# A change to a kernel

A Trainium2 kernel in Tile. Each change is traced through the code before it is run; then its result is given, and at the end why.

## The inputs

From the reference program:

~~~python
kernel_name = 'mk_adj_resnorm_d2_adj_64_948a06'
~~~

The reference program's inputs, by name, type and shape:

~~~text
x: float32 [128, 128, 64]
adj: float32 [128, 128, 128]
L0_gnn_W1: float32 [128, 192]
L0_gnn_b1: float32 [192]
L0_gnn_W2: float32 [192, 64]
L0_gnn_b2: float32 [64]
L1_gnn_W1: float32 [64, 64]
L1_gnn_b1: float32 [64]
L1_gnn_W2: float32 [64, 64]
L1_gnn_b2: float32 [64]
L1_gnn_W_ih: float32 [192, 64]
L1_gnn_b_ih: float32 [192]
L1_gnn_W_hh: float32 [192, 64]
L1_gnn_b_hh: float32 [192]
~~~

## The kernel

This version passes the check below.

~~~python
from contextlib import ExitStack
import concourse.bass as bass
import concourse.tile as tile
from concourse import mybir
from concourse.masks import make_identity, make_upper_triangular
from concourse._compat import with_exitstack
F32 = mybir.dt.float32
BF16 = mybir.dt.bfloat16
I32 = mybir.dt.int32
AF = mybir.ActivationFunctionType
ALU = mybir.AluOpType
AX = mybir.AxisListType
N = 128
F = 64
H = 192
HC = 96
G = 4
W0 = 15
W1 = 6
C = 6
BIGR = 2.0 ** 23
EPS = 1e-5
@with_exitstack
def adj_resnorm_kernel(
    ctx: ExitStack,
    tc: tile.TileContext,
    x: bass.AP,
    xT: bass.AP,
    adjT: bass.AP,
    w1: bass.AP,
    b1: bass.AP,
    w2: bass.AP,
    b2: bass.AP,
    g_w1: bass.AP,
    g_b1: bass.AP,
    g_w2: bass.AP,
    g_b2: bass.AP,
    w_ihT: bass.AP,
    b_ih: bass.AP,
    w_hhT: bass.AP,
    b_hh: bass.AP,
    out: bass.AP,
):
    nc = tc.nc
    NB = x.shape[1]
    ng = NB // G
    const = ctx.enter_context(tc.tile_pool(name="const", bufs=1))
    ident = const.tile([N, N], F32, name="ident")
    make_identity(nc, ident)
    ident_h = const.tile([N, N], BF16, name="ident_h")
    nc.vector.tensor_copy(ident_h, ident)
    upper = const.tile([N, N], F32, name="upper")
    make_upper_triangular(nc, upper)
    incl = const.tile([N, N], BF16, name="incl")
    nc.vector.tensor_copy(incl, upper)
    strict = const.tile([N, N], BF16, name="strict")
    nc.vector.tensor_sub(strict, upper, ident)
    strict_w = const.tile([N, N], BF16, name="strict_w")
    nc.vector.tensor_scalar_mul(strict_w, strict, -float(W1))
    ones_h = const.tile([N, N], BF16, name="ones_h")
    nc.vector.memset(ones_h, 1.0)
    ones = const.tile([1, N], F32, name="ones")
    nc.vector.memset(ones, 1.0)
    nhalf = const.tile([N, G], F32, name="nhalf")
    nc.gpsimd.memset(nhalf, -0.5)
    nseg_all = const.tile([N, NB], BF16, name="nseg_all")
    wb = const.tile([F, H], F32, name="wb")
    nc.sync.dma_start(wb, w1[F : 2 * F, :])
    wa = const.tile([F, H], F32, name="wa")
    nc.sync.dma_start(wa, w1[0:F, :])
    wuv = const.tile([F + 1, 2 * H], F32, name="wuv")
    nc.vector.memset(wuv[F : F + 1, :], 0.0)
    nc.sync.dma_start(wuv[F : F + 1, 0:H], b1.rearrange("(o h) -> o h", o=1))
    nc.vector.tensor_add(wuv[0:F, 0:H], wa, wb)
    nc.vector.tensor_scalar_mul(wuv[0:F, H : 2 * H], wb, -1.0)
    w2c = const.tile([HC, 2, F], F32, name="w2c")
    for c in range(2):
        nc.sync.dma_start(w2c[:, c, :], w2[c * HC : (c + 1) * HC, :])
    nc.vector.tensor_scalar_mul(w2c, w2c, 0.5)
    def row(name, src, n):
        t = const.tile([1, n], F32, name=name)
        nc.sync.dma_start(t, src.rearrange("(o n) -> o n", o=1))
        return t
    b2bc = const.tile([N, F], F32, name="b2bc")
    iota = const.tile([N, N], BF16, name="iota")
    with tc.tile_pool(name="ps_c", bufs=1, space=bass.MemoryType.PSUM) as ps_c:
        b2row = row("b2row", b2, F)
        b2ps = ps_c.tile([N, F], F32, name="b2ps")
        nc.tensor.matmul(b2ps, ones, b2row, start=True, stop=True)
        nc.vector.tensor_copy(b2bc, b2ps)
        ips = ps_c.tile([N, N], F32, name="ips")
        nc.tensor.matmul(ips, ones_h, strict, start=True, stop=True)
        nc.vector.tensor_copy(iota, ips)
    gw1 = const.tile([F, F], F32, name="gw1")
    nc.sync.dma_start(gw1, g_w1)
    gb1 = const.tile([F, 1], F32, name="gb1")
    nc.sync.dma_start(gb1, g_b1.rearrange("(h o) -> h o", o=1))
    gw2 = const.tile([F + 1, F], F32, name="gw2")
    nc.sync.dma_start(gw2[0:F], g_w2)
    nc.sync.dma_start(gw2[F : F + 1], g_b2.rearrange("(o n) -> o n", o=1))
    wcat = const.tile([128, 256], F32, name="wcat")
    nc.vector.memset(wcat, 0.0)
    nc.sync.dma_start(wcat[0:F, 0:128], w_hhT[:, 0:128])
    nc.sync.dma_start(wcat[0:F, 192:256], w_hhT[:, 128:H])
    nc.sync.dma_start(wcat[F:128, 0:H], w_ihT)
    bi = row("bi", b_ih, H)
    bh = row("bh", b_hh, H)
    bcat = const.tile([1, 256], F32, name="bcat")
    nc.vector.tensor_add(bcat[:, 0:128], bi[:, 0:128], bh[:, 0:128])
    nc.vector.tensor_copy(bcat[:, 128:H], bi[:, 128:H])
    nc.vector.tensor_copy(bcat[:, H:256], bh[:, 128:H])
    bias3 = const.tile([N, 2, 256], BF16, name="bias3")
    nc.vector.memset(bias3, 0.0)
    rest = bcat
    for c in range(3):
        piece = const.tile([1, 256], BF16, name=f"piece{c}")
        nc.vector.tensor_copy(piece, rest)
        for i in range(2):
            nc.sync.dma_start(bias3[c : c + 1, i, :], piece)
        if c < 2:
            left = const.tile([1, 256], F32, name=f"left{c}")
            nc.vector.tensor_sub(left, rest, piece)
            rest = left
    def wide(t, n, w=F):
        return t.rearrange("p (g o) -> p g o", o=1).to_broadcast([N, n, w])
    def tail_steps(s, work, ps_w, n, store):
        name = s["name"]
        def layernorm(y, tag, into):
            stats = work.tile([N, n, 6], F32, tag="st" + tag, name=f"stats{tag}_{name}")
            mv = work.tile([N, n, 2], F32, tag="mv" + tag, name=f"mv{tag}_{name}")
            for i in range(n):
                nc.vector.bn_stats(stats[:, i, :], y[:, i, :])
            for i in range(n):
                nc.vector.bn_aggr(mv[:, i, :], stats[:, i, :])
            ve = work.tile([N, n], F32, tag="ve" + tag, name=f"ve{tag}_{name}")
            nc.gpsimd.tensor_scalar(ve, mv[:, :, 1], EPS, None, ALU.add)
            rs = work.tile([N, n], F32, tag="rs" + tag, name=f"rs{tag}_{name}")
            nc.gpsimd.tensor_tensor(rs, ve, nhalf[:, 0:n], ALU.pow)
            yc = work.tile([N, n, F], F32, tag="yc" + tag, name=f"yc{tag}_{name}")
            nc.gpsimd.tensor_tensor(yc, y, mv[:, :, 0:1].to_broadcast([N, n, F]), ALU.subtract)
            nc.gpsimd.tensor_tensor(into, yc, wide(rs, n), ALU.mult)
        def residual0():
            t3 = work.tile([N, n, F], F32, tag="t3", name=f"t3_{name}")
            nc.gpsimd.tensor_tensor(
                t3, b2bc.rearrange("p (o f) -> p o f", o=1).to_broadcast([N, n, F]), wide(s["deg"], n), ALU.mult
            )
            s["t4"] = work.tile([N, n, F], F32, tag="t4", name=f"t4_{name}")
            nc.gpsimd.tensor_tensor(s["t4"], t3, s["x"], ALU.add)
        def second():
            p = ps_w.tile([N, n, F], F32, tag="w", name=f"pw{name}")
            for i in range(n):
                for c in range(2):
                    nc.tensor.matmul(p[:, i, :], s["hmT"][:, i, c, :], w2c[:, c, :], start=c == 0, stop=c == 1)
            y = work.tile([N, n, F], F32, tag="y0", name=f"y0_{name}")
            nc.vector.tensor_add(y, p, s["t4"])
            s["y0"] = y
        def norm0():
            s["x1"] = work.tile([N, n, F], F32, tag="x1", name=f"x1_{name}")
            layernorm(s["y0"], "0", s["x1"])
        def turn():
            s["cat"] = work.tile([128, n, N], F32, tag="cat", name=f"cat{name}")
            p = ps_w.tile([F, n, N], F32, tag="w", name=f"pt{name}")
            for i in range(n):
                nc.tensor.transpose(p[:, i, :], s["x1"][:, i, :], ident)
            nc.scalar.copy(s["cat"][0:F], p)
        def message1():
            p = ps_w.tile([F, n, N], F32, tag="w", name=f"pm{name}")
            nc.tensor.matmul(p, gw1, s["cat"][0:F], start=True, stop=True)
            nc.scalar.activation(s["m1"][0:F], p, AF.Relu, bias=gb1)
        def message2():
            p = ps_w.tile([N, n, F], F32, tag="w", name=f"pn{name}")
            for i in range(n):
                nc.tensor.matmul(p[:, i, :], s["m1"][:, i, :], gw2, start=True, stop=True)
            s["m2"] = work.tile([N, n, F], F32, tag="m2", name=f"m2_{name}")
            nc.scalar.activation(s["m2"], p, AF.Relu)
        def message3():
            p = ps_w.tile([F, n, N], F32, tag="w", name=f"pa{name}")
            for i in range(n):
                nc.tensor.matmul(p[:, i, :], s["m2"][:, i, :], s["adjT"][:, i, :], start=True, stop=True)
            nc.scalar.activation(s["cat"][F:128], p, AF.Relu)
        def gates(i0, i1):
            def step():
                if i0 == 0:
                    s["n"] = work.tile([N, n, F], F32, tag="n", name=f"n_{name}")
                    s["rz"] = work.tile([N, n, 128], F32, tag="rz", name=f"rz{name}")
                m = i1 - i0
                p = ps_w.tile([N, m, 256], F32, tag="w", name=f"pg{name}")
                nc.tensor.matmul(p, ones_h, bias3[:, 0:m, :], start=True, stop=False)
                for i in range(m):
                    nc.tensor.matmul(p[:, i, :], s["cat"][:, i0 + i, :], wcat, start=False, stop=i == m - 1)
                nc.scalar.activation(s["rz"][:, i0:i1], p[:, :, 0:128], AF.Sigmoid)
                t = work.tile([N, m, F], F32, tag="rh", name=f"rh{name}")
                nc.vector.tensor_mul(t, s["rz"][:, i0:i1, 0:F], p[:, :, 192:256])
                nc.vector.tensor_add(s["n"][:, i0:i1], p[:, :, 128:192], t)
            return step
        def update():
            t = work.tile([N, n, F], F32, tag="tn", name=f"tn{name}")
            nc.scalar.activation(t, s["n"], AF.Tanh)
            a = work.tile([N, n, F], F32, tag="ua", name=f"ua{name}")
            nc.gpsimd.tensor_tensor(a, s["x1"], t, ALU.subtract)
            b = work.tile([N, n, F], F32, tag="ub", name=f"ub{name}")
            nc.gpsimd.tensor_tensor(b, a, s["rz"][:, :, F:128], ALU.mult)
            c = work.tile([N, n, F], F32, tag="uc", name=f"uc{name}")
            nc.gpsimd.tensor_tensor(c, b, t, ALU.add)
            y = work.tile([N, n, F], F32, tag="y1", name=f"y1_{name}")
            nc.gpsimd.tensor_tensor(y, c, s["x1"], ALU.add)
            s["y1"] = y
        def norm1():
            o = work.tile([N, n, F], F32, tag="o", name=f"o_{name}")
            layernorm(s["y1"], "1", o)
            store(o)
        gs = [gates(i, min(i + 2, n)) for i in range(0, n, 2)]
        return [residual0, second, norm0, turn, message1, message2, message3] + gs + [update, norm1]
    with ExitStack() as fast:
        loads = fast.enter_context(tc.tile_pool(name="loads", bufs=3))
        prep = fast.enter_context(tc.tile_pool(name="prep", bufs=2))
        main = fast.enter_context(tc.tile_pool(name="main", bufs=2))
        work = fast.enter_context(tc.tile_pool(name="work", bufs=2))
        ps_g = fast.enter_context(tc.tile_pool(name="ps_g", bufs=2, space=bass.MemoryType.PSUM))
        ps_w = fast.enter_context(tc.tile_pool(name="ps_w", bufs=2, space=bass.MemoryType.PSUM))
        def with_ones(name):
            t = loads.tile([F + 1, G, N], F32, tag=name, name=name, bufs=1)
            nc.gpsimd.memset(t[F : F + 1], 1.0)
            return t
        xTs = [with_ones(f"xT{i}") for i in range(3)]
        m1s = [with_ones(f"m1_{i}") for i in range(2)]
        zeros = loads.tile([N, 512], BF16, name="zeros", bufs=1)
        nc.vector.memset(zeros, 0.0)
        for i in range(2):
            p = ps_g.tile([N, 3, 512], F32, tag="g", name="pv")
            for c in range(3):
                nc.tensor.matmul(p[:, c, :], ones_h, zeros, start=True, stop=True)
        def load(s):
            g = s["g"]
            gs = slice(g * G, (g + 1) * G)
            s["adjT"] = loads.tile([N, G, N], F32, tag="adjT", name=f"adjT{g}")
            nc.sync.dma_start(s["adjT"], adjT[:, gs, :])
            s["xT"] = xTs[g % 3]
            nc.sync.dma_start(s["xT"][0:F], xT[:, gs, :])
            s["x"] = loads.tile([N, G, F], F32, tag="x", name=f"x{g}")
            nc.sync.dma_start(s["x"], x[:, gs, :])
            s["m1"] = m1s[g % 2]
        def prep_steps(s):
            g = s["g"]
            def masks():
                s["maskT"] = prep.tile([N, G, N], BF16, tag="maskT", name=f"maskT{g}")
                nc.gpsimd.tensor_scalar(s["maskT"], s["adjT"], 0.0, None, ALU.is_gt)
            def ranks():
                p = ps_w.tile([N, G, N], F32, tag="w", name=f"pc{g}")
                nc.tensor.matmul(p, incl, s["maskT"], start=True, stop=True)
                s["rankT"] = prep.tile([N, G, N], BF16, tag="rankT", name=f"rankT{g}")
                nc.vector.tensor_mul(s["rankT"], p, s["maskT"])
            def degrees():
                p = ps_w.tile([N, G], F32, tag="w", name=f"pd{g}")
                for i in range(G):
                    nc.tensor.matmul(p[:, i : i + 1], s["maskT"][:, i, :], ones_h[:, 0:1], start=True, stop=True)
                s["deg"] = prep.tile([N, G], F32, tag="deg", name=f"deg{g}", bufs=3)
                nc.scalar.copy(s["deg"], p)
            def counts():
                ov = prep.tile([N, G], F32, tag="ov", name=f"ov{g}")
                nc.gpsimd.tensor_scalar(ov, s["deg"], -float(W0), 0.0, ALU.add, ALU.max)
                up = prep.tile([N, G], F32, tag="up", name=f"up{g}")
                nc.gpsimd.tensor_scalar(up, ov, 1.0 / W1, (W1 - 1) / (2.0 * W1), ALU.mult, ALU.add)
                rnd = prep.tile([N, G], F32, tag="rnd", name=f"rnd{g}")
                nc.gpsimd.tensor_scalar(rnd, up, BIGR, None, ALU.add)
                s["nseg"] = nseg_all[:, g * G : (g + 1) * G]
                nc.gpsimd.tensor_scalar(s["nseg"], rnd, BIGR, None, ALU.subtract)
                s["wseg"] = prep.tile([N, G], BF16, tag="wseg", name=f"wseg{g}")
                nc.gpsimd.tensor_scalar(s["wseg"], s["nseg"], float(W1), None, ALU.mult)
                tot = prep.tile([N, G], F32, tag="tot", name=f"tot{g}")
                nc.gpsimd.tensor_scalar(tot, s["wseg"], float(W0), None, ALU.add)
                s["tot"] = tot
                npad = prep.tile([N, G], F32, tag="npad", name=f"npad{g}")
                nc.gpsimd.tensor_tensor(npad, tot, s["deg"], ALU.subtract)
                s["less"] = prep.tile([N, G], F32, tag="less", name=f"less{g}")
                nc.gpsimd.tensor_tensor(s["less"], s["deg"], npad, ALU.subtract)
            def offsets():
                p = ps_w.tile([N, 2, G], F32, tag="w", name=f"po{g}")
                for c, m in enumerate((strict, incl)):
                    nc.tensor.matmul(p[:, c, :], m, s["nseg"], start=True, stop=True)
                s["off"] = prep.tile([N, 2, G], BF16, tag="off", name=f"off{g}")
                nc.scalar.copy(s["off"], p)
            def turned():
                p = ps_w.tile([N, G, N], BF16, tag="w", name=f"pr{g}")
                for i in range(G):
                    nc.tensor.transpose(p[:, i, :], s["rankT"][:, i, :], ident_h)
                s["rank"] = prep.tile([N, G, N], BF16, tag="rank", name=f"rank{g}")
                nc.scalar.copy(s["rank"], p)
            def rows():
                sides = []
                for c in range(2):
                    t = prep.tile([N, G, N], BF16, tag=f"side{c}", name=f"side{c}_{g}")
                    nc.vector.tensor_tensor(
                        t,
                        iota.rearrange("p (o n) -> p o n", o=1).to_broadcast([N, G, N]),
                        s["off"][:, c, :].rearrange("p (g o) -> p g o", o=1).to_broadcast([N, G, N]),
                        ALU.is_ge,
                    )
                    sides.append(t)
                s["past"] = sides[1]
                s["own"] = prep.tile([N, G, N], BF16, tag="own", name=f"own{g}")
                nc.vector.tensor_sub(s["own"], sides[0], sides[1])
            def owners():
                p = ps_w.tile([N, G, N], BF16, tag="w", name=f"pq{g}")
                for i in range(G):
                    nc.tensor.transpose(p[:, i, :], s["own"][:, i, :], ident_h)
                s["ownT"] = prep.tile([N, G, N], F32, tag="ownT", name=f"ownT{g}")
                nc.scalar.copy(s["ownT"], p)
            def places():
                p = ps_w.tile([N, G, N], F32, tag="w", name=f"ps{g}")
                nc.tensor.matmul(
                    p, ones_h, strict_w.rearrange("p (o n) -> p o n", o=1).to_broadcast([N, G, N]), start=True, stop=False
                )
                for i in range(G):
                    nc.tensor.matmul(
                        p[:, i, :], s["wseg"][:, i : i + 1].to_broadcast([N, N]), s["past"][:, i, :], start=False, stop=False
                    )
                    nc.tensor.matmul(p[:, i, :], s["rank"][:, i, :], s["own"][:, i, :], start=False, stop=i == G - 1)
                s["place"] = prep.tile([N, G, N], BF16, tag="place", name=f"place{g}")
                nc.scalar.copy(s["place"], p)
            def picks(name, n, src, first, i0, i1):
                def step():
                    if i0 == 0:
                        s[name] = prep.tile([N, n, G, N], BF16, tag=name, name=f"{name}_{g}")
                    for i in range(i0, i1):
                        nc.vector.tensor_scalar(s[name][:, i], s[src], float(first + i), None, ALU.is_equal)
                return step
            def values(i):
                def step():
                    if i == 0:
                        s["u"] = prep.tile([N, G, H], F32, tag="u", name=f"u{g}")
                        for c in range(3):
                            s[f"b{c}"] = prep.tile([N, G, 2 * H], BF16, tag=f"b{c}", name=f"b{c}_{g}")
                    p = ps_w.tile([N, 2 * H], F32, tag="w", name=f"pu{g}")
                    nc.tensor.matmul(p, s["xT"][:, i, :], wuv, start=True, stop=True)
                    nc.scalar.copy(s["b0"][:, i, :], p)
                    nc.scalar.copy(s["u"][:, i, :], p[:, 0:H])
                    r = prep.tile([N, 2 * H], F32, tag="r", name=f"r{g}")
                    nc.vector.tensor_sub(r, p, s["b0"][:, i, :])
                    nc.scalar.copy(s["b1"][:, i, :], r)
                    nc.gpsimd.tensor_tensor(s["b2"][:, i, :], r, s["b1"][:, i, :], ALU.subtract)
                return step
            return [
                masks, ranks, values(0), degrees, counts, values(1), offsets, turned, values(2), rows, places,
                picks("pick0", W0, "rankT", 1, 0, 5), owners, picks("pick0", W0, "rankT", 1, 5, 10), values(3),
                picks("pick0", W0, "rankT", 1, 10, W0), picks("pick1", W1, "place", W0 + 1, 0, 3),
                picks("pick1", W1, "place", W0 + 1, 3, W1),
            ]
        stretches = [(0, 0, C), (0, C, 2 * C), (0, 2 * C, W0), (1, 0, W1)]
        def view(p, m):
            if m == C:
                return p[:, :, 0 : 2 * H].rearrange("p c (b h) -> p c b h", b=2)
            return p[:, 0:m, 0:H].rearrange("p c (b h) -> p c b h", b=1)
        def seed(s, i, k):
            t, a, b = stretches[k]
            p = ps_g.tile([N, 3, 512], F32, tag="g", name="pv")
            v = view(p, b - a)
            src = s["us"] if t else s["u"][:, i, :]
            nc.scalar.copy(v, src.rearrange("p (c b h) -> p c b h", c=1, b=1).to_broadcast(list(v.shape)))
            return p
        def before(s, i):
            g = s["g"]
            p = ps_w.tile([N, H], F32, tag="w", name=f"pz{g}")
            for c in range(3):
                nc.tensor.matmul(p, s["own"][:, i, :], s[f"b{c}"][:, i, 0:H], start=c == 0, stop=c == 2)
            s["us"] = main.tile([N, H], F32, tag="us", name=f"us{g}")
            nc.scalar.copy(s["us"], p)
            most = main.tile([N, H], F32, tag="most", name=f"most{g}")
            nc.scalar.activation(most, s["u"][:, i, :], AF.Copy, scale=s["tot"][:, i : i + 1])
            nc.vector.scalar_tensor_tensor(
                out=s["part"][:, 3, :], in0=s["u"][:, i, :], scalar=s["less"][:, i : i + 1], in1=most,
                op0=ALU.mult, op1=ALU.min,
            )
        def slots(s, i, k, p):
            t, a, b = stretches[k]
            g = s["g"]
            if k == 0:
                s["part"] = main.tile([N, 4, H], F32, tag="part", name=f"part{g}")
            pick = s[f"pick{t}"]
            v = view(p, b - a)
            for j in range(a, b):
                q = (j - a) // v.shape[2], (j - a) % v.shape[2]
                for c in range(3):
                    nc.tensor.matmul(
                        v[:, q[0], q[1], :], pick[:, j, i, :], s[f"b{c}"][:, i, H : 2 * H],
                        start=False, stop=c == 2, skip_group_check=True,
                    )
            if t:
                s["part1"] = main.tile([N, H], F32, tag="part1", name=f"part1_{g}")
            nc.vector.tensor_reduce(
                s["part1"] if t else s["part"][:, k, :], v.rearrange("p c b h -> p h c b"), AX.XY, ALU.add,
                apply_absolute_value=True,
            )
            if k == 0:
                before(s, i)
            if k == 2:
                f = s["part"]
                nc.gpsimd.tensor_tensor(f[:, 0:2], f[:, 0:2], f[:, 2:4], ALU.add)
                nc.gpsimd.tensor_tensor(f[:, 0], f[:, 0], f[:, 1], ALU.add)
        def sums(s, i, part, part1):
            g = s["g"]
            if i == 0:
                s["hmT"] = main.tile([HC, G, 2, N], F32, tag="hmT", name=f"hmT{g}")
            p = ps_w.tile([HC, 2, N], F32, tag="w", name=f"ph{g}")
            for c in range(2):
                cs = slice(c * HC, (c + 1) * HC)
                vs = slice(H + c * HC, H + (c + 1) * HC)
                nc.tensor.matmul(p[:, c, :], part[:, 0, cs], ident, start=True, stop=False)
                nc.tensor.matmul(p[:, c, :], part1[:, cs], s["ownT"][:, i, :], start=False, stop=False)
                for b in range(3):
                    nc.tensor.matmul(p[:, c, :], s[f"b{b}"][:, i, vs], s["maskT"][:, i, :], start=False, stop=b == 2)
            nc.scalar.copy(s["hmT"][:, i], p)
        states = [{"g": g, "name": str(g)} for g in range(ng)]
        def storer(g):
            return lambda o: nc.sync.dma_start(out[:, g * G : (g + 1) * G, :], o)
        load(states[0])
        if ng > 1:
            load(states[1])
        for st in prep_steps(states[0]):
            st()
        todo = [(g, i, k) for g in range(ng) for i in range(G) for k in range(len(stretches))]
        ahead = seed(states[0], 0, 0)
        pend = None
        at = 0
        per = G * len(stretches)
        for g in range(ng):
            s = states[g]
            first, second = [], []
            if g > 0:
                first = tail_steps(states[g - 1], work, ps_w, G, storer(g - 1))
            if g + 2 < ng:
                second.append(lambda g=g: load(states[g + 2]))
            if g + 1 < ng:
                second += prep_steps(states[g + 1])
            side = [second.pop(0)] if second else []
            while first or second:
                if len(second) * (per + 1) >= len(first) * (per + 1) and second:
                    side.append(second.pop(0))
                if first:
                    side.append(first.pop(0))
            n = 0
            for i in range(G):
                for k in range(len(stretches)):
                    p = ahead
                    at += 1
                    ahead = seed(states[todo[at][0]], todo[at][1], todo[at][2]) if at < len(todo) and k + 1 else None
                    slots(s, i, k, p)
                    if k == 1 and pend:
                        sums(*pend)
                        pend = None
                    if k == len(stretches) - 1:
                        pend = (s, i, s["part"], s["part1"])
                    if i == 0 and k == 0:
                        continue
                    while n < len(side) and (n + 1) * (per - 1) <= (i * len(stretches) + k) * (len(side) + 1):
                        side[n]()
                        n += 1
            for st in side[n:]:
                st()
            if g > 0:
                states[g - 1].clear()
        sums(*pend)
        for st in tail_steps(states[ng - 1], work, ps_w, G, storer(ng - 1)):
            st()
    with ExitStack() as slow:
        one = slow.enter_context(tc.tile_pool(name="one", bufs=1))
        ps_o = slow.enter_context(tc.tile_pool(name="ps_o", bufs=1, space=bass.MemoryType.PSUM))
        pt = ps_o.tile([1, NB], F32, name="pt")
        nc.tensor.matmul(pt, ones_h[:, 0:1], nseg_all, start=True, stop=True)
        most = one.tile([1, 1], F32, name="most")
        nc.vector.tensor_reduce(most, pt, AX.X, ALU.max)
        most_i = one.tile([1, 1], I32, name="most_i")
        nc.vector.tensor_copy(most_i, most)
        flag = nc.values_load(most_i, min_val=0, max_val=N * N)
        with tc.If(flag > N):
            with tc.For_i(0, NB, 1) as b:
                s = {"name": "d"}
                bs = bass.ds(b, 1)
                s["adjT"] = one.tile([N, 1, N], F32, name="d_adjT")
                nc.sync.dma_start(s["adjT"], adjT[:, bs, :])
                s["x"] = one.tile([N, 1, F], F32, name="d_x")
                nc.sync.dma_start(s["x"], x[:, bs, :])
                dxT = one.tile([F + 1, 1, N], F32, name="d_xT")
                nc.sync.dma_start(dxT[0:F], xT[:, bs, :])
                nc.gpsimd.memset(dxT[F : F + 1], 1.0)
                maskT = one.tile([N, N], BF16, name="d_maskT")
                nc.vector.tensor_scalar(maskT, s["adjT"][:, 0, :], 0.0, None, ALU.is_gt)
                pm = ps_o.tile([N, N], BF16, tag="m", name="d_pm")
                nc.tensor.transpose(pm, maskT, ident_h)
                mask = one.tile([N, N], BF16, name="d_mask")
                nc.vector.tensor_copy(mask, pm)
                s["deg"] = one.tile([N, 1], F32, name="d_deg")
                nc.vector.tensor_reduce(s["deg"], mask, AX.X, ALU.add)
                pd = ps_o.tile([HC, N], F32, tag="d", name="d_pd")
                nc.tensor.matmul(pd, ones_h[:, 0:HC], maskT, start=True, stop=True)
                degb = one.tile([HC, N], F32, name="d_degb")
                nc.vector.tensor_copy(degb, pd)
                u, nu, v, acc = [], [], [], []
                for c in range(2):
                    for what, at in ((u, c * HC), (v, H + c * HC)):
                        p = ps_o.tile([HC, N], F32, tag="d", name="d_p")
                        nc.tensor.matmul(p, wuv[:, at : at + HC], dxT[:, 0, :], start=True, stop=True)
                        t = one.tile([HC, N], F32, name=f"d_uv{at}")
                        nc.vector.tensor_copy(t, p)
                        what.append(t)
                    t = one.tile([HC, N], F32, name=f"d_nu{c}")
                    nc.vector.tensor_scalar_mul(t, u[c], -1.0)
                    nu.append(t)
                    acc.append(one.tile([HC, N], F32, name=f"d_acc{c}"))
                for j in range(N):
                    m = ps_o.tile([HC, N], F32, tag="j", name="d_m", bufs=3)
                    nc.tensor.matmul(m, ident_h[:, j : j + 1].to_broadcast([N, HC]), mask, start=True, stop=True)
                    for c in range(2):
                        o = one.tile([HC, N], F32, tag="junk", name="d_junk", bufs=2)
                        nc.vector.scalar_tensor_tensor(
                            out=o, in0=v[c], scalar=nu[c][:, j : j + 1], in1=m,
                            op0=ALU.max, op1=ALU.mult, accum_out=acc[c][:, j : j + 1],
                        )
                hmT = one.tile([HC, 1, 2, N], F32, name="d_hmT")
                for c in range(2):
                    t = one.tile([HC, N], F32, tag="nd", name="d_nd")
                    nc.vector.tensor_mul(t, u[c], degb)
                    nc.vector.tensor_add(t, t, acc[c])
                    nc.vector.tensor_scalar_mul(hmT[:, 0, c, :], t, 2.0)
                s["hmT"] = hmT
                s["m1"] = one.tile([F + 1, 1, N], F32, name="d_m1")
                nc.gpsimd.memset(s["m1"][F : F + 1], 1.0)
                for st in tail_steps(s, one, ps_o, 1, lambda o: nc.sync.dma_start(out[:, bs, :], o)):
                    st()
def kernel(**inputs):
    import numpy as np
    import concourse.bacc as bacc
    from concourse.bass_utils import run_bass_kernel_spmd
    a = {name: np.asarray(v) for name, v in inputs.items()}
    laid = [
        ("x", a["x"].transpose(1, 0, 2)),
        ("xT", a["x"].transpose(2, 0, 1)),
        ("adjT", a["adj"].transpose(2, 0, 1)),
        ("w1", a["L0_gnn_W1"]),
        ("b1", a["L0_gnn_b1"]),
        ("w2", a["L0_gnn_W2"]),
        ("b2", a["L0_gnn_b2"]),
        ("g_w1", a["L1_gnn_W1"]),
        ("g_b1", a["L1_gnn_b1"]),
        ("g_w2", a["L1_gnn_W2"]),
        ("g_b2", a["L1_gnn_b2"]),
        ("w_ihT", a["L1_gnn_W_ih"].T),
        ("b_ih", a["L1_gnn_b_ih"]),
        ("w_hhT", a["L1_gnn_W_hh"].T),
        ("b_hh", a["L1_gnn_b_hh"]),
    ]
    nc = bacc.Bacc("TRN2", target_bir_lowering=False, num_devices=1)
    arrays, args = {}, []
    for name, v in laid:
        v = np.ascontiguousarray(v)
        arrays[f"in_{name}_dram"] = v
        args.append(
            nc.dram_tensor(f"in_{name}_dram", v.shape, mybir.dt.from_np(v.dtype), kind="ExternalInput").ap()
        )
    nb = a["x"].shape[0]
    args.append(nc.dram_tensor("out_dram", (N, nb, F), F32, kind="ExternalOutput").ap())
    with tile.TileContext(nc) as tc:
        adj_resnorm_kernel(tc, *args)
    r = run_bass_kernel_spmd(nc, [arrays], core_ids=[0])
    return np.ascontiguousarray(r.results[0]["out_dram"].transpose(1, 0, 2))
~~~

## The check

Each version is built for the chip and then run in the instruction-level simulator with its race detector on. The run must end, and the outputs must be finite and agree with the reference within bounds. A version can fail by a data race, a semaphore race, a deadlock, NaN or inf, wrong values, a read of memory that it has not written, or a refusal by the build. The simulator fills memory that was never written with NaN and refuses most reads of bytes that still belong to an earlier tile. Tile gives a tile its slot at its first write; tiles of one tag take their slots in the order in which the code first writes them, while other ready work may be reordered; a deadlock over slots is found when the kernel is built. The race detector takes semaphore waits and drains, with what follows from them, as order. Queue order serves between TensorE's matmuls and transposes, except in the row-tile case below; on another engine it does not order a compute instruction's write after an earlier compute instruction's read, whatever the distance. It also counts as data races, when nothing orders them, two engines on one PSUM bank and 32-partition quadrant, reads included; two matmuls from different row tiles of one tiling mode into one bank and quadrant; and two Pool instructions in which different Q7 cores both read or both write the same 16 partitions, the cores being counted from each operand's start partition. A wait on an engine's compute instruction covers its earlier compute instructions. Most reads of SBUF or PSUM bytes last written under another tensor's name are refused, padding included.

## Change 1, to the kernel above

~~~diff
--- before.py
+++ after.py
@@ -15,9 +15,10 @@
 H = 192
 HC = 96
 G = 4
-W0 = 15
-W1 = 6
-C = 6
+K = 64
+W0 = 8
+W1 = 4
+C = 2
 BIGR = 2.0 ** 23
 EPS = 1e-5
 @with_exitstack
@@ -53,6 +54,13 @@
     make_upper_triangular(nc, upper)
     incl = const.tile([N, N], BF16, name="incl")
     nc.vector.tensor_copy(incl, upper)
+    incl2 = const.tile([N, N], BF16, name="incl2")
+    nc.vector.tensor_copy(incl2, upper)
+    nc.vector.memset(incl2[0:K, K:N], 0.0)
+    halves = const.tile([N, 2], BF16, name="halves")
+    nc.vector.memset(halves, 0.0)
+    for h in range(2):
+        nc.vector.memset(halves[h * K : (h + 1) * K, h : h + 1], 1.0)
     strict = const.tile([N, N], BF16, name="strict")
     nc.vector.tensor_sub(strict, upper, ident)
     strict_w = const.tile([N, N], BF16, name="strict_w")
@@ -216,7 +224,7 @@
         prep = fast.enter_context(tc.tile_pool(name="prep", bufs=2))
         main = fast.enter_context(tc.tile_pool(name="main", bufs=2))
         work = fast.enter_context(tc.tile_pool(name="work", bufs=2))
-        ps_g = fast.enter_context(tc.tile_pool(name="ps_g", bufs=2, space=bass.MemoryType.PSUM))
+        ps_g = fast.enter_context(tc.tile_pool(name="ps_g", bufs=3, space=bass.MemoryType.PSUM))
         ps_w = fast.enter_context(tc.tile_pool(name="ps_w", bufs=2, space=bass.MemoryType.PSUM))
         def with_ones(name):
             t = loads.tile([F + 1, G, N], F32, tag=name, name=name, bufs=1)
@@ -226,9 +234,9 @@
         m1s = [with_ones(f"m1_{i}") for i in range(2)]
         zeros = loads.tile([N, 512], BF16, name="zeros", bufs=1)
         nc.vector.memset(zeros, 0.0)
-        for i in range(2):
-            p = ps_g.tile([N, 3, 512], F32, tag="g", name="pv")
-            for c in range(3):
+        for i in range(3):
+            p = ps_g.tile([N, 2, 512], F32, tag="g", name="pv")
+            for c in range(2):
                 nc.tensor.matmul(p[:, c, :], ones_h, zeros, start=True, stop=True)
         def load(s):
             g = s["g"]
@@ -247,18 +255,20 @@
                 nc.gpsimd.tensor_scalar(s["maskT"], s["adjT"], 0.0, None, ALU.is_gt)
             def ranks():
                 p = ps_w.tile([N, G, N], F32, tag="w", name=f"pc{g}")
-                nc.tensor.matmul(p, incl, s["maskT"], start=True, stop=True)
+                nc.tensor.matmul(p, incl2, s["maskT"], start=True, stop=True)
                 s["rankT"] = prep.tile([N, G, N], BF16, tag="rankT", name=f"rankT{g}")
                 nc.vector.tensor_mul(s["rankT"], p, s["maskT"])
             def degrees():
-                p = ps_w.tile([N, G], F32, tag="w", name=f"pd{g}")
+                p = ps_w.tile([N, G, 2], F32, tag="w", name=f"pd{g}")
                 for i in range(G):
-                    nc.tensor.matmul(p[:, i : i + 1], s["maskT"][:, i, :], ones_h[:, 0:1], start=True, stop=True)
+                    nc.tensor.matmul(p[:, i, :], s["maskT"][:, i, :], halves, start=True, stop=True)
                 s["deg"] = prep.tile([N, G], F32, tag="deg", name=f"deg{g}", bufs=3)
-                nc.scalar.copy(s["deg"], p)
+                nc.vector.tensor_reduce(s["deg"], p, AX.X, ALU.add)
+                s["larger"] = prep.tile([N, G], F32, tag="larger", name=f"larger{g}")
+                nc.vector.tensor_reduce(s["larger"], p, AX.X, ALU.max)
             def counts():
                 ov = prep.tile([N, G], F32, tag="ov", name=f"ov{g}")
-                nc.gpsimd.tensor_scalar(ov, s["deg"], -float(W0), 0.0, ALU.add, ALU.max)
+                nc.gpsimd.tensor_scalar(ov, s["larger"], -float(W0), 0.0, ALU.add, ALU.max)
                 up = prep.tile([N, G], F32, tag="up", name=f"up{g}")
                 nc.gpsimd.tensor_scalar(up, ov, 1.0 / W1, (W1 - 1) / (2.0 * W1), ALU.mult, ALU.add)
                 rnd = prep.tile([N, G], F32, tag="rnd", name=f"rnd{g}")
@@ -268,7 +278,7 @@
                 s["wseg"] = prep.tile([N, G], BF16, tag="wseg", name=f"wseg{g}")
                 nc.gpsimd.tensor_scalar(s["wseg"], s["nseg"], float(W1), None, ALU.mult)
                 tot = prep.tile([N, G], F32, tag="tot", name=f"tot{g}")
-                nc.gpsimd.tensor_scalar(tot, s["wseg"], float(W0), None, ALU.add)
+                nc.gpsimd.tensor_scalar(tot, s["wseg"], 2.0, 2.0 * W0, ALU.mult, ALU.add)
                 s["tot"] = tot
                 npad = prep.tile([N, G], F32, tag="npad", name=f"npad{g}")
                 nc.gpsimd.tensor_tensor(npad, tot, s["deg"], ALU.subtract)
@@ -342,20 +352,17 @@
                 return step
             return [
                 masks, ranks, values(0), degrees, counts, values(1), offsets, turned, values(2), rows, places,
-                picks("pick0", W0, "rankT", 1, 0, 5), owners, picks("pick0", W0, "rankT", 1, 5, 10), values(3),
-                picks("pick0", W0, "rankT", 1, 10, W0), picks("pick1", W1, "place", W0 + 1, 0, 3),
-                picks("pick1", W1, "place", W0 + 1, 3, W1),
+                picks("pick0", W0, "rankT", 1, 0, 4), owners, picks("pick0", W0, "rankT", 1, 4, W0), values(3),
+                picks("pick1", W1, "place", W0 + 1, 0, 2), picks("pick1", W1, "place", W0 + 1, 2, W1),
             ]
-        stretches = [(0, 0, C), (0, C, 2 * C), (0, 2 * C, W0), (1, 0, W1)]
-        def view(p, m):
-            if m == C:
-                return p[:, :, 0 : 2 * H].rearrange("p c (b h) -> p c b h", b=2)
-            return p[:, 0:m, 0:H].rearrange("p c (b h) -> p c b h", b=1)
+        stretches = [(0, a) for a in range(0, W0, C)] + [(1, a) for a in range(0, W1, C)]
+        no = W0 // C
+        def view(p):
+            return p[:, :, 0 : C * H].rearrange("p c (b h) -> p c b h", b=C)
         def seed(s, i, k):
-            t, a, b = stretches[k]
-            p = ps_g.tile([N, 3, 512], F32, tag="g", name="pv")
-            v = view(p, b - a)
-            src = s["us"] if t else s["u"][:, i, :]
+            p = ps_g.tile([N, 2, 512], F32, tag="g", name="pv")
+            v = view(p)
+            src = s["us"] if stretches[k][0] else s["u"][:, i, :]
             nc.scalar.copy(v, src.rearrange("p (c b h) -> p c b h", c=1, b=1).to_broadcast(list(v.shape)))
             return p
         def before(s, i):
@@ -368,34 +375,39 @@
             most = main.tile([N, H], F32, tag="most", name=f"most{g}")
             nc.scalar.activation(most, s["u"][:, i, :], AF.Copy, scale=s["tot"][:, i : i + 1])
             nc.vector.scalar_tensor_tensor(
-                out=s["part"][:, 3, :], in0=s["u"][:, i, :], scalar=s["less"][:, i : i + 1], in1=most,
+                out=s["part"][:, no, :], in0=s["u"][:, i, :], scalar=s["less"][:, i : i + 1], in1=most,
                 op0=ALU.mult, op1=ALU.min,
             )
         def slots(s, i, k, p):
-            t, a, b = stretches[k]
+            t, a = stretches[k]
             g = s["g"]
             if k == 0:
-                s["part"] = main.tile([N, 4, H], F32, tag="part", name=f"part{g}")
+                s["part"] = main.tile([N, no + 1, H], F32, tag="part", name=f"part{g}")
+            if k == no:
+                s["part1"] = main.tile([N, 2, H], F32, tag="part1", name=f"part1_{g}")
             pick = s[f"pick{t}"]
-            v = view(p, b - a)
-            for j in range(a, b):
-                q = (j - a) // v.shape[2], (j - a) % v.shape[2]
+            v = view(p)
+            for j in range(C):
                 for c in range(3):
-                    nc.tensor.matmul(
-                        v[:, q[0], q[1], :], pick[:, j, i, :], s[f"b{c}"][:, i, H : 2 * H],
-                        start=False, stop=c == 2, skip_group_check=True,
-                    )
-            if t:
-                s["part1"] = main.tile([N, H], F32, tag="part1", name=f"part1_{g}")
+                    for h in range(2):
+                        ks = slice(h * K, (h + 1) * K)
+                        nc.tensor.matmul(
+                            v[:, h, j, :], pick[ks, a + j, i, :], s[f"b{c}"][ks, i, H : 2 * H],
+                            start=False, stop=c == 2, skip_group_check=True,
+                        )
             nc.vector.tensor_reduce(
-                s["part1"] if t else s["part"][:, k, :], v.rearrange("p c b h -> p h c b"), AX.XY, ALU.add,
+                s["part1"][:, k - no, :] if t else s["part"][:, k, :], v.rearrange("p c b h -> p h c b"), AX.XY, ALU.add,
                 apply_absolute_value=True,
             )
             if k == 0:
                 before(s, i)
-            if k == 2:
+            if k == no - 1:
                 f = s["part"]
                 nc.gpsimd.tensor_tensor(f[:, 0:2], f[:, 0:2], f[:, 2:4], ALU.add)
+                nc.gpsimd.tensor_tensor(f[:, 0], f[:, 0], f[:, 4], ALU.add)
+                nc.gpsimd.tensor_tensor(f[:, 0], f[:, 0], f[:, 1], ALU.add)
+            if k == no + 1:
+                f = s["part1"]
                 nc.gpsimd.tensor_tensor(f[:, 0], f[:, 0], f[:, 1], ALU.add)
         def sums(s, i, part, part1):
             g = s["g"]
@@ -406,7 +418,7 @@
                 cs = slice(c * HC, (c + 1) * HC)
                 vs = slice(H + c * HC, H + (c + 1) * HC)
                 nc.tensor.matmul(p[:, c, :], part[:, 0, cs], ident, start=True, stop=False)
-                nc.tensor.matmul(p[:, c, :], part1[:, cs], s["ownT"][:, i, :], start=False, stop=False)
+                nc.tensor.matmul(p[:, c, :], part1[:, 0, cs], s["ownT"][:, i, :], start=False, stop=False)
                 for b in range(3):
                     nc.tensor.matmul(p[:, c, :], s[f"b{b}"][:, i, vs], s["maskT"][:, i, :], start=False, stop=b == 2)
             nc.scalar.copy(s["hmT"][:, i], p)
@@ -445,7 +457,7 @@
                     at += 1
                     ahead = seed(states[todo[at][0]], todo[at][1], todo[at][2]) if at < len(todo) and k + 1 else None
                     slots(s, i, k, p)
-                    if k == 1 and pend:
+                    if k == 2 and pend:
                         sums(*pend)
                         pend = None
                     if k == len(stretches) - 1:
@@ -532,6 +544,9 @@
     import concourse.bacc as bacc
     from concourse.bass_utils import run_bass_kernel_spmd
     a = {name: np.asarray(v) for name, v in inputs.items()}
+    order = np.argsort([bin(i).count("1") % 2 for i in range(N)], kind="stable")
+    a["x"] = a["x"][:, order]
+    a["adj"] = a["adj"][:, order][:, :, order]
     laid = [
         ("x", a["x"].transpose(1, 0, 2)),
         ("xT", a["x"].transpose(2, 0, 1)),
@@ -562,4 +577,4 @@
     with tile.TileContext(nc) as tc:
         adj_resnorm_kernel(tc, *args)
     r = run_bass_kernel_spmd(nc, [arrays], core_ids=[0])
-    return np.ascontiguousarray(r.results[0]["out_dram"].transpose(1, 0, 2))
+    return np.ascontiguousarray(r.results[0]["out_dram"].transpose(1, 0, 2)[:, np.argsort(order)])
~~~

### Trace

1. The diff, in order.
 - Constants: `K = 64`, `W0 = 8`, `W1 = 4`, `C = 2`.
 - Consts: new `incl2` [128,128] and `halves` [128,2], both BF16.
 - Pools: `ps_g` goes from 2 slots of 3 banks to 3 slots of 2 banks, and the zero matmuls follow.
 - `ranks` uses `incl2`. `degrees` writes [N,G,2] and reduces it by add and by max into `deg` and `larger`. `counts` uses `larger` and doubles `tot`.
 - Picks shrink, stretches become six pairs, and `view` is uniform.
 - `slots` issues K=64 matmuls per half. `part` is [N,5,H] and `part1` is [N,2,H].
 - `sums` reads `part1[:, 0, cs]` and is called at `k == 2`.
 - Host: nodes are permuted and the output is un-permuted.

2. PSUM space. `ps_g` takes 3 × 2 = 6 banks and `ps_w` takes 2, so 8 in all. `ps_c` is closed before and `ps_o` opens after. In SBUF, `pick0` falls from 15360 to 8192 B per slot and `pick1` from 6144 to 4096, while `part` grows by 768 and `part1` by 768. The total shrinks.

3. Do the row tiles collide? `pick[ks, ...]` and `b{c}[ks, ...]` start at partition 0 or 64, so they are two row tiles of a 64-row mode. The output is `v[:, h, j, :]`. The tile is [N,2,512] FP32, so index h is exactly one 2 KiB bank, and j=0,1 take columns 0..191 and 192..383 of it. Half 0 writes only the first bank and half 1 only the second. Every slot is two banks, so the split holds on reuse. The Trainium skill (PSUM page) makes a collision a matter of one bank × quadrant, and here the row tiles never share a bank. The consumer's wait on the last matmul covers the earlier ones.

4. The written bits. The seed comes from ScalarE and the matmuls use `start=False`, so all used columns need their bits set. The warm-up writes 512 columns of both banks of three tiles with `start=True`, and no later `ps_g` matmul has `start=True`. This needs the three warm-up tiles to occupy three different slots. The earlier code needed the same with two. The printed lines do not show how a freed slot is chosen. If slots rotate, all six banks are covered. This stays a residual risk, since the third tile's first write comes later after the first tile's end than any did before.

5. Ranks. `incl` has 1 where k ≤ m. `incl2[0:K, K:N] = 0` removes the lower half from nodes m ≥ 64, and for m < 64 only k ≤ m < 64 counted already. The rank is therefore within a half, at most 64, exact in BF16.

6. Degrees. `halves` is zeroed, then column h is set on rows 64h..64h+63. The stationary operand is `maskT[:, i, :]` and the moving one has 2 columns, giving [N,2] per graph. Each of the four `start=True` matmuls only overwrites, so cleared bits of its neighbours do no harm. The reductions over X give [N,G], and VectorE may read PSUM. `larger` is written before `counts` reads it.

7. Segment count. `up = ov/4 + 0.375`. For ov = 0, 1, 4, 5 it is 0.375, 0.625, 1.375, 1.625, rounding to 0, 1, 1, 2. For ov = 2, 3 it is 0.875 and 1.125, both rounding to 1. This is the ceiling of ov/4.

8. Places. For a row m owned by n, the sum is -4m + 4·start + rank = rank - 4(m - start). `pick1` tests 9..12, which are ranks 9..12 in the first segment and 13..16 in the next. Both halves share the segment row but are picked on separate partitions. A non-neighbour has rank 0 and gives at most 0. An unowned row gives at most 0. Rounding of large negative values in BF16 cannot reach 9.

9. Padding identity. First-stage slots number 2·8 = 16, and each segment adds 2·4 = 8 = 2·W1. `tot = 2*wseg + 16` matches. The min of (deg - npad)u and tot·u equals deg·u - npad·|u|, so padding cancels for both signs.

10. Stretches: (0,0),(0,2),(0,4),(0,6),(1,0),(1,2), with `no = 4`. At k=0 `part` is made, the reduce writes index 0, and `before` writes index 4 and `us`. At k=1..3 the reduces write 1..3. At k=3, Pool adds 2:4 into 0:2, then index 4, then index 1: all five are included and all were written. At k=4 `part1` is made and index 0 written, at k=5 index 1, then they are added. The seed for k=4 is coded at k=3, after `us` at k=0. The Pool operands of these adds all start at partition 0, so each core keeps its own partitions.

11. Is the later `sums` still ahead of the tail's `second`? Here per = 24. In a middle group side has 29 steps and `second` is index 4: 5·23 = 115 ≤ 30t gives t = 4. In group ng-2 there are 28: 115 ≤ 29t gives t = 4. In the last group there are 11 and the index is 1: 46 ≤ 12t gives t = 4. `sums` is at t = 2, so `hmT` is complete in all cases.

12. Could `masks` wait on a slot for ever? In group ng-2, `masks` is index 0: 23 ≤ 29t gives t = 1, one trip before `sums`, which still reads `maskT` of g-1. Two slots exist, so `masks` waits for that release. What does `sums` need? `part` and `part1` of the previous trip come from earlier Pool work. Its `ps_w` tile precedes that of `ranks`, which is index 1: 46 ≤ 29t, so t = 2, after `sums`. Nothing `sums` needs comes from `masks`, and k=1, k=2 slots need no Pool instruction. There is no cycle. In a middle group `masks` is index 1, at t = 2, coded after `sums`.

13. Next group's readiness: the last step index falls within the group, and leftovers run in `for st in side[n:]`. The ahead seed at (3,5) needs only `u` from values(0), run by t = 5 or so.

14. Slots of `part`, `part1`, `us` (2 each): `part` of trip i+2 needs `sums` of trip i, coded at trip i+1, k=2. None of these three tags is asked for a third live tile.

15. Host. `order` is 64 even-parity then 64 odd-parity nodes. `x` and both axes of `adj` are permuted, weights carry no node axis, and `[:, np.argsort(order)]` inverts on the node axis after the transpose. More than 128 segments in a graph goes to the slow path, whose own formula does not use W0 or W1.

16. Weighing. No certain fault appears. The riskiest new access is the pair of 64-row tiles accumulating at once, closed by `v[:, h, j, :]` putting each half in its own bank. What remains is the slot choice of the three warm-up tiles: a skipped slot would not get its bits from the warm-up. The forecast is a pass.

Verdict before the run: it passes the check (chance of passing: 83 in 100).

### Result

The version passed the check. It also gave the right result on a Trainium2 chip.

## Why change 1 passed

A near version failed with a data race:

~~~text
PsumBankConflict: PSUM bank conflict (core 0): PE WRITE(pv_324) and the earlier PE WRITE(pv_324) both use PSUM bank 0, partitions 0-31, and nothing orders them: the earlier instruction is PE instruction #51 and engine PE is only synchronized with PE instructions through #43. PSUM collision: two Tensor Engine matmuls from different row tiles (stationary operands at SBUF partitions 0 and 64, tiling mode 64x128) write the same PSUM bank quadrant (partitions 0-127 and 0-127) without ordering. The PE array runs different row tiles of one tiling mode concurrently; on trn2 this is NRT error 1004 (PSUM_COLLISION) at 4 or more fp32 columns per matmul and silently wrong sums at 1-2 columns.
[cut]
~~~

From that version to this one (the hunks that bear on the fault; 11 others are left out):

~~~diff
--- before.py
+++ after.py
@@ -354,16 +352,16 @@
                 return step
             return [
-                masks, ranks, values(0), degrees, ranks1, counts, values(1), offsets, turned, values(2), rows, places,
-                picks("pick0", WH, "rankT", 1, 0, 4), owners, picks("pick0", WH, "rankT", 1, 4, WH), values(3),
-                picks("pick1", W1, "place", 1, 0, 3), picks("pick1", W1, "place", 1, 3, W1),
+                masks, ranks, values(0), degrees, counts, values(1), offsets, turned, values(2), rows, places,
+                picks("pick0", W0, "rankT", 1, 0, 4), owners, picks("pick0", W0, "rankT", 1, 4, W0), values(3),
+                picks("pick1", W1, "place", W0 + 1, 0, 2), picks("pick1", W1, "place", W0 + 1, 2, W1),
             ]
-        stretches = [(0, 0, C), (0, C, 2 * C), (0, 2 * C, W0), (1, 0, W1)]
-        def view(p, m):
-            return p[:, 0 : m // 2, 0 : 2 * H].rearrange("p c (b h) -> p c b h", b=2)
+        stretches = [(0, a) for a in range(0, W0, C)] + [(1, a) for a in range(0, W1, C)]
+        no = W0 // C
+        def view(p):
+            return p[:, :, 0 : C * H].rearrange("p c (b h) -> p c b h", b=C)
         def seed(s, i, k):
-            t, a, b = stretches[k]
-            p = ps_g.tile([N, 3, 512], F32, tag="g", name="pv")
-            v = view(p, b - a)
-            src = s["us"] if t else s["u"][:, i, :]
+            p = ps_g.tile([N, 2, 512], F32, tag="g", name="pv")
+            v = view(p)
+            src = s["us"] if stretches[k][0] else s["u"][:, i, :]
             nc.scalar.copy(v, src.rearrange("p (c b h) -> p c b h", c=1, b=1).to_broadcast(list(v.shape)))
             return p
@@ -378,41 +376,37 @@
             nc.scalar.activation(most, s["u"][:, i, :], AF.Copy, scale=s["tot"][:, i : i + 1])
             nc.vector.scalar_tensor_tensor(
-                out=s["part"][:, 3, :], in0=s["u"][:, i, :], scalar=s["less"][:, i : i + 1], in1=most,
+                out=s["part"][:, no, :], in0=s["u"][:, i, :], scalar=s["less"][:, i : i + 1], in1=most,
                 op0=ALU.mult, op1=ALU.min,
             )
         def slots(s, i, k, p):
-            t, a, b = stretches[k]
+            t, a = stretches[k]
             g = s["g"]
             if k == 0:
-                s["part"] = main.tile([N, 4, H], F32, tag="part", name=f"part{g}")
+                s["part"] = main.tile([N, no + 1, H], F32, tag="part", name=f"part{g}")
+            if k == no:
+                s["part1"] = main.tile([N, 2, H], F32, tag="part1", name=f"part1_{g}")
             pick = s[f"pick{t}"]
-            v = view(p, b - a)
-            pairs = {C: [((0, 0), (1, 1)), ((2, 0), (0, 1)), ((1, 0), (2, 1))], 4: [((0, 0), (1, 0)), ((0, 1), (1, 1))]}
-            todo = []
-            if t:
-                for j in range(a, b):
-                    for c in range(3):
-                        todo.append(((j // 2, j % 2), slice(0, N), j, c))
-            else:
-                for j, pair in enumerate(pairs[b - a]):
-                    for c in range(3):
-                        for h in range(2):
-                            todo.append((pair[h], slice(h * K, (h + 1) * K), a // 2 + j, c))
-            for q, ks, j, c in todo:
-                nc.tensor.matmul(
-                    v[:, q[0], q[1], :], pick[ks, j, i, :], s[f"b{c}"][ks, i, H : 2 * H],
-                    start=False, stop=c == 2, skip_group_check=True,
-                )
-            if t:
-                s["part1"] = main.tile([N, H], F32, tag="part1", name=f"part1_{g}")
+            v = view(p)
+            for j in range(C):
+                for c in range(3):
+                    for h in range(2):
+                        ks = slice(h * K, (h + 1) * K)
+                        nc.tensor.matmul(
+                            v[:, h, j, :], pick[ks, a + j, i, :], s[f"b{c}"][ks, i, H : 2 * H],
+                            start=False, stop=c == 2, skip_group_check=True,
+                        )
             nc.vector.tensor_reduce(
-                s["part1"] if t else s["part"][:, k, :], v.rearrange("p c b h -> p h c b"), AX.XY, ALU.add,
+                s["part1"][:, k - no, :] if t else s["part"][:, k, :], v.rearrange("p c b h -> p h c b"), AX.XY, ALU.add,
                 apply_absolute_value=True,
             )
             if k == 0:
                 before(s, i)
-            if k == 2:
+            if k == no - 1:
                 f = s["part"]
                 nc.gpsimd.tensor_tensor(f[:, 0:2], f[:, 0:2], f[:, 2:4], ALU.add)
+                nc.gpsimd.tensor_tensor(f[:, 0], f[:, 0], f[:, 4], ALU.add)
+                nc.gpsimd.tensor_tensor(f[:, 0], f[:, 0], f[:, 1], ALU.add)
+            if k == no + 1:
+                f = s["part1"]
                 nc.gpsimd.tensor_tensor(f[:, 0], f[:, 0], f[:, 1], ALU.add)
         def sums(s, i, part, part1):
~~~

The riskiest point is two row tiles accumulating at once. The code takes `pick[ks, ...]` and `s[f"b{c}"][ks, ...]` from partitions 0 to 63 or 64 to 127. Both halves write all 128 output partitions, so only the bank can separate them.

The write `v[:, h, j, :]` does that. In `ps_g.tile([N, 2, 512], F32, ...)` one step of the middle index is 512 × 4 = 2048 bytes, exactly one bank. `view` keeps both values of j in columns 0 to 383. Half 0 therefore stays in the first bank and half 1 in the second, in both stages.

The near version used three banks and `pairs`. Its C case begins `((0, 0), (1, 1)), ((2, 0), (0, 1))`. Half 0 of the first pair writes bank 0 of the tile, then half 1 of the second pair writes that bank too. The third pair, `((1, 0), (2, 1))`, repeats the crossing in the other two banks. The message names two writes to `pv_324` in PSUM bank 0 from stationary operands at partitions 0 and 64, with nothing ordering them. Bank 0 of the tile is the likely match, because the message prints no columns.

The rule is in the message and the PSUM page: different row tiles of one tiling mode must not write one bank and quadrant unordered.

The trace in hindsight. The forecast was right, and step 3 decided it for the real reason: index h is one bank, so the row tiles never share one. The near version's message confirms that this was the live risk.

One phrase is false. Step 12 says "k=1, k=2 slots need no Pool instruction". Their matmuls read `b2`, which `nc.gpsimd.tensor_tensor(s["b2"]...)` writes. That write belongs to preparation coded before the `masks` in question, so the finding of no cycle stands.

The counts in steps 2, 7 and 11 recompute correctly: 8 banks, side lengths 29, 28 and 11, and `second` at trip 4 each time.

Step 4 rested on a guess about how the three warm-up tiles get their slots. The simulator pass and the right result on the chip remove the doubt for this build.

To carry over. When a full-row matmul is split into row tiles, list for each PSUM bank which start partitions of the stationary operand write it. Each bank and quadrant should belong to one row tile of a tiling mode for as long as nothing orders the writes.
